# A change to a kernel

A Trainium2 kernel in raw Bass. Each change is traced through the code before it is run; then its result is given, and at the end why.

## The inputs

The reference program's inputs, by name, type and shape:

~~~text
L0_attn_x: float32 [16, 256, 128]
L0_attn_w_q: float32 [128, 1024]
L0_attn_w_k: float32 [128, 1024]
L0_attn_w_v: float32 [128, 2048]
L0_attn_w_a: float32 [128, 16]
L0_attn_w_b: float32 [128, 16]
L0_attn_w_g: float32 [128, 2048]
L0_attn_w_out: float32 [2048, 128]
L0_attn_A_log: float32 [16]
L0_attn_dt_bias: float32 [16]
L0_attn_conv_q: float32 [1024, 4]
L0_attn_conv_k: float32 [1024, 4]
L0_attn_conv_v: float32 [2048, 4]
L0_attn_norm_w: float32 [128]
L0_ffn_gate_w: float32 [8, 128]
L0_ffn_wg: float32 [8, 128, 176]
L0_ffn_wu: float32 [8, 128, 176]
L0_ffn_wd: float32 [8, 176, 128]
L0_ffn_swg: float32 [128, 352]
L0_ffn_swu: float32 [128, 352]
L0_ffn_swd: float32 [352, 128]
~~~

## The kernel

This version passes the check below. Parts that the changes do not touch are left out, as marked.

~~~python
from contextlib import ExitStack
import concourse.bass as bass
from concourse import mybir
F32 = mybir.dt.float32
I32 = mybir.dt.int32
ALU = mybir.AluOpType
ACT = mybir.ActivationFunctionType
AX_X = mybir.AxisListType.X
P = 128
HEADS = 16
DK = 64
DV = 128
TAPS = 4
TILES = 2
TOK = TILES * P
PAD = TAPS - 1
BLOCKS = 2 * HEADS * DK // P
QBLOCKS = BLOCKS // 2
GROUPS = 8
SUPERS = 4
# ... lines 21 to 24 left out
EXPERTS = 8
INTER = 176
UNIT = 2 * INTER
CHUNKS = EXPERTS // 2 + 1
# ... lines 29 to 34 left out
C_ID, C_LE, C_GT, C_YM = 0, 128, 256, 384
C_IND = C_YM + 64 * len(LEVELS)
C_SUB = C_IND + 4 * HEADS - 2
C_END = C_SUB + SUB * SUB
def build_layer(nc, x, w_q, w_k, w_v, w_a, w_b, w_g, w_out, A_log, dt_bias, conv_q, conv_k, conv_v,
                norm_w, gate_w, wg, wu, wd, swg, swu, swd, consts, out):
    batches = x.shape[0]
    with ExitStack() as ctx:
        def sb(name, shape, dt=F32):
            return ctx.enter_context(nc.sbuf_tensor(name, shape, dt))
        def sem(name):
            return ctx.enter_context(nc.semaphore(name))
# ... lines 47 to 50 left out
        w_ab = sb("w_ab", [P, 2 * HEADS])
        w_up1 = sb("w_up1", [P, HID])
        w_up2 = sb("w_up2", [P, HID])
        w_down = sb("w_down", [P, CHUNKS, 3, P])
# ... lines 55 to 57 left out
        dt_row = sb("dt_row", [P, HEADS])
        decay_row = sb("decay_row", [P, HEADS])
        con = sb("con", [P, C_END])
        rank_row = sb("rank_row", [P, EXPERTS])
        ident = con[:, C_ID:C_ID + P]
# ... lines 63 to 68 stand in the diff
        eb = sb("eb", [P, GROUPS, 4, P])
        nt = sb("nt", [P, GROUPS, 4, P])
        inverses = sb("inverses", [P, 2, SUPERS, 8, HALF])
# ... lines 72 to 77 left out
        ktok = sb("ktok", [P, HEADS, DK])
# ... lines 79 to 82 left out
        x2 = sb("x2", [P, TILES, P])
        xn2 = sb("xn2", [P, TILES, P])
# ... lines 85 to 98 left out
        zT = [zTbuf[:, i, :] for i in range(2)]
        hT = hTbuf[:, :]
# ... lines 101 to 122 left out
        def over_cols(v, n):
            return v.unsqueeze(2).broadcast_to([P, v.shape[1], n])
        def over_heads(v, n):
# ... lines 126 to 160 stand in the diff
            if u < len(units):
                out_ += [("up", u)]
            if 1 <= u <= len(units):
                out_ += [("flip", u - 1)]
            if 2 <= u < len(units) + 2:
                out_ += [("down", u - 2)]
            return out_
        def all_expert_steps():
            out_ = []
            for u in range(len(units) + 2):
                if 1 <= u <= len(units):
# ... lines 172 to 179 stand in the diff
                if what == "up":
                    out_ += [("up1", *at), ("up2", *at)]
                elif what == "flip":
                    out_ += [("zT", *at)]
# ... lines 184 to 193 stand in the diff
            order += [("gam", 0), ("norms", 0)] + [("decay", g) for g in range(EARLY_DECAYS)]
# ... lines 195 to 202 stand in the diff
            order += [(k, g) for g in range(4, 8) for k in ("o", "qs")]
            order += [("oT", g) for g in range(4)] + [("attn", 0)]
            order += [("oT", g) for g in range(4, 8)] + [("attn", 1)]
            return order
        def assign(order):
            fill_at, before, last_in, turns, held = {}, {}, {}, [0] * 8, {}
            n = 0
# ... lines 210 to 215 stand in the diff
                b = n % 8
                n += 1
                fill_at[key] = (b, turns[b])
# ... lines 219 to 225 left out
        fill_at, before = {}, {}
        bank_filled = [sem(f"bank_filled{i}") for i in range(8)]
        def bank(*key):
            return banks[fill_at[key][0]]
        def full(*key):
            return bank_filled[fill_at[key][0]]
        def await_fill(eng, *key):
# ... lines 233 to 243 stand in the diff
        sq_ready = sem("sq_ready")
        v_ready = sem("v_ready")
# ... lines 246 to 270 left out
        inv_stored = sem("inv_stored")
        inv_loaded = sem("inv_loaded")
        inv_zeroed = sem("inv_zeroed")
# ... lines 274 to 285 left out
        route_args = sem("route_args")
# ... lines 287 to 292 left out
        out_ready = sem("out_ready")
        out_stored = sem("out_stored")
        dve_step = sem("dve_step")
        conv_step = sem("conv_step")
        norms_read = sem("norms_read")
        x2_done = sem("x2_done")
        zT_used = sem("zT_used")
# ... lines 300 to 306 stand in the diff
            route_args, route_exps, w_exp_ready, sg_ready, sgw_ready, z_ready, zT_ready, out_ready, out_stored,
            dve_step]
# ... lines 309 to 313 left out
        read_by = {
# ... lines 315 to 318 left out
            "Y": lambda n, s: (y_masked, SUPERS * level(n) + s + 1),
            "TY": lambda n, s: (t_ready, SUPERS * level(n) + s + 1),
            "WY": lambda n, s: (w_ready, SUPERS * level(n) + s + 1),
            "Y64": lambda s: (y64_ready, s + 1), "W64": lambda s: (full_ready, s + 1),
# ... lines 323 to 329 stand in the diff
            if key in before:
                what, *at = before[key]
                pe.wait_ge(*read_by[what](*at))
        def sm(i, n=32):
            return small[:, i, 0:TILES * n].rearrange("p (c n) -> p c n", c=TILES)
        ab_arg, ab_exp, abt1, abt2, abt3, abt4 = (sm(i) for i in range(6))
        g_tok, beta_tok, m_tok, b_tok = (sm(6 + i, HEADS) for i in range(4))
# ... lines 337 to 345 left out
        with nc.Block() as block:
            @block.sync
            def _(sp):
# ... lines 349 to 366 left out
                with nc.allow_non_contiguous_dma(reason="the router's weights are small"):
                    for dst, src in loads:
                        sp.dma_start(dst, src).then_inc(weights_in, 16)
                sp.wait_ge(weights_in, 16 * len(loads))
            @block.scalar
            def _(act):
# ... lines 373 to 380 left out
                nc.scalar.activation(decay_row[:, :], decay_row[:, :], ACT.Exp).then_inc(prep_done, 1)
            @block.vector
            def _(dve):
                nc.vector.memset(wexp[:, :, EXPERTS:EXPERTS + 2], 1.0)
                for e in range(EXPERTS):
                    nc.vector.memset(rank_row[:, e:e + 1], float(EXPERTS - e))
                dve.wait_ge(raw_in, 16 * 3)
# ... lines 388 to 396 stand in the diff
            before.clear()
            before.update(found[1])
            def tiles_of_seq(t, b):
                at = slice(b, b + 1) if isinstance(b, int) else bass.ds(b, 1)
                return t[at, :, :].rearrange("o (c p) d -> p (o c) d", p=P)
# ... lines 402 to 409 stand in the diff
                            rows = slice(SUB * k, SUB * (k + 1))
                            sp.dma_start(sub_in[:, k].rearrange("g s t -> s g t"), n_rows[rows, :, rows]).then_inc(sub_stored, 16)
                        sp.wait_ge(sub_stored, 16 * SUBS)
                        sp.dma_start(sub_n, by_partition(sub_in)).then_inc(sub_loaded, 16)
                        sp.wait_ge(sub_solved, 1)
                        sp.dma_start(by_partition(sub_out[1]), sub_w).then_inc(inv_stored, 16)
                        sp.wait_ge(sub_solved, 2)
                        sp.dma_start(by_partition(sub_out[0]), sub_t).then_inc(inv_stored, 16)
                        sp.wait_ge(inv_stored, 32)
                        sp.wait_ge(inv_zeroed, 1)
                        blocks = inverses[:, :, :, :, :].rearrange("p m s i t -> p (m s i) t")
                        for k in range(SUBS):
                            rows = slice(SUB * k, SUB * (k + 1))
                            cols = slice(SUB * k % HALF, SUB * k % HALF + SUB)
                            sp.dma_start(blocks[rows, :, cols], sub_out.rearrange("m g b s t -> (m g) b s t")[:, k]
                                         .rearrange("g s t -> s g t")).then_inc(inv_loaded, 16)
                    if experts:
                        sp.wait_ge(out_ready, TILES)
                        sp.dma_start(tiles_of_seq(out, b_out), xn2[:, :, :]).then_inc(out_stored, 16)
                        sp.wait_ge(out_stored, 16)
                @block.tensor
                def _(pe):
                    T = nc.tensor
                    def mm(o, l, r, start=True, stop=True):
                        return T.matmul(o, l, r, start=start, stop=stop)
                    def experts_input():
# ... lines 436 to 439 left out
                        last.then_inc(full("hT", 0), 1)
# ... lines 441 to 444 left out
                        last.then_inc(full("route", 0), 1)
                    def up(u):
                        k, c = units[u]
                        for what, w in (("up1", w_up1), ("up2", w_up2)):
                            claim(pe, what, u)
                            mm(bank(what, u)[:, 0:UNIT], hT[:, c * P:(c + 1) * P],
                               w[:, UNIT * k:UNIT * (k + 1)]).then_inc(full(what, u), 1)
                    def flip(u):
# ... lines 453 to 455 left out
                        for j in range(3):
                            w = min(P, UNIT - j * P)
                            last = T.transpose(bank("zT", u)[0:w, j * P:(j + 1) * P], zf[u % 2][:, j * P:j * P + w], ident)
                        last.then_inc(full("zT", u), 1)
                    def down(u):
                        k, c = units[u]
# ... lines 462 to 494 stand in the diff
                            last = mm(bank(what, i)[:, TOK * j:TOK * (j + 1)], w[:, (2 * i + j) * P:(2 * i + j + 1) * P], xT[:, :])
                        last.then_inc(full(what, i), 1)
                    def fill_gate(i):
                        c, n = i // 4, i % 4
                        claim(pe, "gate", i)
                        mm(bank("gate", i)[:, :], xT[:, c * P:(c + 1) * P],
                           w_gate[:, 512 * n:512 * (n + 1)]).then_inc(full("gate", i), 1)
# ... lines 502 to 506 left out
                    def decays(g):
                        claim(pe, "decay", g)
# ... lines 509 to 515 stand in the diff
                        pe.wait_ge(sq_ready, j // 2 + 1)
                        at = C_IND + 2 * HEADS - 2 - 2 * j
                        last = mm(bank("norms", 0)[0:2 * HEADS, 0:TOK], con[:, at:at + 2 * HEADS], sq[:, j, :],
# ... lines 519 to 521 left out
                    last.then_inc(full("norms", 0), 1)
# ... lines 523 to 527 left out
                    last.then_inc(full("normsT", 0), 1)
# ... lines 529 to 533 left out
                    for g in range(GROUPS):
                        claim(pe, "kk", g)
                        pe.wait_ge(qk_ready, BLOCKS // 2)
                        for k, h in enumerate(heads_of(g)):
                            kT = head_T(h, g // 4, QBLOCKS)
# ... lines 539 to 546 stand in the diff
                        claim(pe, "qk_", g)
                        for k, h in enumerate(heads_of(g)):
                            last = mm(bank("qk_", g)[:, k * P:(k + 1) * P], head_T(h, g // 4, QBLOCKS), head_T(h, g // 4, 0))
                        last.then_inc(full("qk_", g), 1)
                    def fill_ktok(q):
# ... lines 552 to 554 left out
                        last.then_inc(full("ktok", q), 1)
                    def fill_vt(i):
# ... lines 557 to 561 left out
                        last.then_inc(full("vt", i), 1)
                    def fill_Y(n, s):
                        claim(pe, "Y", n, s)
                        if level(n) == 0:
                            pe.wait_ge(inv_loaded, 16 * SUBS)
                        else:
                            pe.wait_ge(t_ready, SUPERS * (level(n) - 1) + s + 1)
# ... lines 569 to 611 left out
                    def solve(g):
# ... lines 613 to 615 left out
                        if c == 0:
                            pe.wait_ge(r_ready, max(vt_order.index(2 * q), vt_order.index(2 * q + 1)) + 1)
# ... lines 618 to 621 left out
                        last.then_inc(full("y", g), 1)
                    def attend(g):
                        claim(pe, "o", g)
                        pe.wait_ge(p_ready, qk_order.index(g) + 1)
# ... lines 626 to 628 left out
                        last.then_inc(full("o", g), 1)
                    def read_state(what, g, block0):
                        claim(pe, what, g)
                        pe.wait_ge(state_ready, (g - 4) // 2 + 1)
                        for k, h in enumerate(heads_of(g)):
# ... lines 634 to 639 stand in the diff
                        claim(pe, "state", q)
                        pe.wait_ge(ktok_ready, q + 1)
# ... lines 642 to 645 left out
                        last.then_inc(full("state", q), 1)
# ... lines 647 to 655 left out
                    for c in range(TILES):
                        for g in range(4 * c, 4 * c + 4):
# ... lines 658 to 661 left out
                            last.then_inc(full("oT", g), 1)
# ... lines 663 to 668 left out
                        last.then_inc(full("attn", c), 1)
                @block.scalar
                def _(act):
                    A = nc.scalar
                    def copy_hT():
                        await_fill(act, "hT", 0)
                        A.activation(hT, bank("hT", 0)[:, 0:TOK], ACT.Copy).then_inc(hT_ready, 1)
                    def route_exp():
                        act.wait_ge(route_args, 1)
                        A.activation(rt[1], rt[0], ACT.Exp).then_inc(route_exps, 1)
                    def silu_up(u):
                        await_fill(act, "up1", u)
                        if u >= 2:
                            await_fill(act, "zT", u - 2)
                        A.activation(zf[u % 2], bank("up1", u)[:, 0:UNIT], ACT.Silu).then_inc(sg_ready, 1)
                    def copy_zT(u):
                        await_fill(act, "zT", u)
                        if u >= 2:
                            act.wait_ge(zT_used, u - 1)
                        A.activation(zT[u % 2][:, 0:2 * P], bank("zT", u)[:, 0:2 * P], ACT.Copy)
# ... lines 689 to 694 stand in the diff
                        for what, *at in all_expert_steps():
                            if what == "up":
                                silu_up(*at)
                            elif what == "flip":
                                copy_zT(*at)
# ... lines 700 to 709 stand in the diff
                            last = A.activation(dst[:, 2 * i + j, :], bank(what, i)[:, TOK * j:TOK * (j + 1)], ACT.Copy,
                                                scale=taps[:, first_block + 2 * i + j, TAPS - 1:TAPS])
                        last.then_inc(done, 1)
                    def silu_gate(i):
                        c, n = i // 4, i % 4
                        await_fill(act, "gate", i)
                        A.activation(sgate[:, c, 4 * n:4 * n + 4, :].rearrange("p h d -> p (h d)"), bank("gate", i)[:, :],
                                     ACT.Silu).then_inc(sgate_ready, 1)
                    def silu_qk(i):
                        act.wait_ge(conv_done, i + 1)
                        v = qkT[:, 2 * i:2 * i + 2, :]
                        A.activation(v, v, ACT.Silu).then_inc(qk_ready, 1)
                        act.wait_ge(qk_ready, i + 1)
                        A.activation(sq[:, 2 * i:2 * i + 2, :], v, ACT.Square).then_inc(sq_ready, 1)
# ... lines 724 to 731 left out
                    def decay_exp(g):
                        await_fill(act, "decay", g)
# ... lines 734 to 748 left out
                    for what, *at in merges(experts):
# ... lines 750 to 761 left out
                        elif what == "vt":
# ... lines 763 to 766 left out
                            await_fill(act, "vt", *at)
                            A.activation(vr[:, c, 4 * n:4 * n + 4, :].rearrange("p h d -> p (h d)"), bank("vt", *at)[:, :],
                                         ACT.Copy).then_inc(v_ready, 1)
                        elif what == "Y64":
                            s, = at
                            await_fill(act, "Y64", s)
                            A.activation(ymid[HALF:P, s, :, :].rearrange("p i t -> p (i t)"), bank("Y64", s)[HALF:P, :],
                                         ACT.Copy).then_inc(y64_ready, 1)
                        elif what == "W64":
                            s, = at
                            await_fill(act, "W64", s)
                            A.activation(nt[0:HALF, 2 * s:2 * s + 2, :, HALF:P].rearrange("p a k t -> p (a k) t"),
                                         bank("W64", s)[0:HALF, :].rearrange("p (i t) -> p i t", i=8),
                                         ACT.Copy).then_inc(full_ready, 1)
                    def copy_y(g):
                        await_fill(act, "y", g)
                        A.activation(by_group(ysol, g), bank("y", g)[:, :].rearrange("p (k d) -> p k d", k=4),
                                     ACT.Copy).then_inc(y_ready, 1)
                    def copy_o(g):
                        await_fill(act, "o", g)
                        A.activation(by_group(vr, g), bank("o", g)[:, :].rearrange("p (k d) -> p k d", k=4),
                                     ACT.Copy).then_inc(o_copied, 1)
                    def squares(g):
                        scratch = tinv[:, g % 4].rearrange("p i t -> p (i t)")
                        for k, h in enumerate(heads_of(g)):
# ... lines 792 to 799 stand in the diff
                                     ACT.Copy).then_inc(state_ready, 1)
                    for g in range(4):
# ... lines 802 to 806 left out
                    def copy_oT(g):
                        await_fill(act, "oT", g)
                        A.activation(oT[:, g, :, :].rearrange("p k t -> p (k t)"), bank("oT", g)[:, :],
                                     ACT.Copy).then_inc(oT_ready, 1)
# ... lines 811 to 816 left out
                def _(dve):
                    V = nc.vector
                    steps = [0]
                    def link(ins):
                        steps[0] += 1
                        ins.then_inc(dve_step, 1)
                        dve.wait_ge(dve_step, steps[0])
# ... lines 824 to 830 left out
                    def layernorm(src, dst, done):
                        for c in range(TILES):
                            V.bn_stats(stats[:, c, 0:6], src[:, c, :]).then_inc(dve_step, 1)
                        steps[0] += TILES
                        dve.wait_ge(dve_step, steps[0])
                        for c in range(TILES):
                            V.bn_aggr(mv[:, c, :], stats[:, c, 0:6]).then_inc(dve_step, 1)
                        steps[0] += TILES
                        dve.wait_ge(dve_step, steps[0])
                        var, rstd, tmp = nw1[:, 0:TILES], nw1[:, 8:8 + TILES], nw1[:, 16:16 + TILES]
                        link(V.tensor_scalar(var, mv[:, :, 1], LN_EPS, None, ALU.add))
                        rsqrt(rstd, var, tmp)
                        for c in range(TILES):
                            last = V.tensor_scalar(dst[:, c, :], src[:, c, :], mv[:, c, 0:1], rstd[:, c:c + 1],
                                                   ALU.subtract, ALU.mult)
                        last.then_inc(done, 1)
# ... lines 847 to 850 left out
                    def route_logits():
                        await_fill(dve, "route", 0)
                        logits = bank("route", 0)[:, 0:TILES * EXPERTS].rearrange("p (c e) -> p c e", c=TILES)
                        row_max(rtmax, logits)
                        V.tensor_tensor(rt[0], logits, over_cols(rtmax, EXPERTS), ALU.subtract).then_inc(route_args, 1)
# ... lines 856 to 875 left out
                    def expert_unit(u):
                        await_fill(dve, "up2", u)
                        dve.wait_ge(sgw_ready, u + 1)
# ... lines 879 to 886 stand in the diff
                        route_weights()
                        for u in range(len(units)):
                            expert_unit(u)
                        expert_outputs()
# ... lines 891 to 905 stand in the diff
                        for d in range(1, TAPS):
                            for j in range(2):
# ... lines 908 to 917 left out
                                    ins.then_inc(step, 1)
                    def conv_qk(i):
# ... lines 920 to 949 stand in the diff
                    dve.wait_ge(norms_read, 1)
                    rsqrt(rs_qk, z_qk, sm(16))
# ... lines 952 to 954 left out
                    V.tensor_tensor(b_tok, b_tok, beta_tok, ALU.mult).then_inc(b_ready, 1)
# ... lines 956 to 958 left out
                    for g in range(GROUPS):
# ... lines 960 to 962 left out
                        await_fill(dve, "kk", g)
# ... lines 964 to 989 left out
                    def weigh_qk(g):
                        dve.wait_ge(kscale_ready, 4)
                        await_fill(dve, "qk_", g)
                        V.tensor_tensor(eb[:, g], bank("qk_", g)[:, :].rearrange("p (k t) -> p k t", k=4), eb[:, g],
                                        ALU.mult).then_inc(p_ready, 1)
                    for what, *at in merges(experts):
# ... lines 996 to 998 left out
                        elif what == "qk_":
                            weigh_qk(*at)
                        elif what == "weigh":
# ... lines 1002 to 1007 stand in the diff
                            await_fill(dve, "ktok", q)
                            V.tensor_tensor(ktok[:, 8 * q:8 * q + 8, :], bank("ktok", q)[:, :].rearrange("p (h d) -> p h d", h=8),
                                            over_cols(kscale[:, 8 * q:8 * q + 8], DK), ALU.mult).then_inc(ktok_ready, 1)
                        elif what == "Y":
                            n, s = at
                            mask = con[:, C_YM + HALF * level(n):C_YM + HALF * (level(n) + 1)]
                            await_fill(dve, "Y", n, s)
                            V.tensor_tensor(ymid[:, s], as_halves(bank("Y", n, s)[:, :]), over_heads(mask, 8),
                                            ALU.mult).then_inc(y_masked, 1)
                        elif what == "TY":
                            n, s = at
                            await_fill(dve, "TY", n, s)
                            V.tensor_tensor(tinv[:, s], as_halves(bank("TY", n, s)[:, :]), tinv[:, s], ALU.add)\
                                .then_inc(t_ready, 1)
                        elif what == "WY":
                            n, s = at
                            await_fill(dve, "WY", n, s)
# ... lines 1025 to 1027 left out
                            else:
                                for lo in (0, HALF):
                                    r = slice(lo, lo + HALF)
                                    last = V.tensor_tensor(
# ... lines 1032 to 1037 stand in the diff
                        for k, h in enumerate(heads_of(g)):
                            last = V.scalar_tensor_tensor(out=vr[:, 1, h, :], in0=bank("ks", g)[:, k * P:(k + 1) * P],
                                                          scalar=neg_gamma[:, h:h + 1], in1=vr[:, 1, h, :],
                                                          op0=ALU.mult, op1=ALU.add)
                        last.then_inc(r1_ready, 1)
                    for g in range(4):
                        dve.wait_ge(squares_ready, g + 1)
                        V.tensor_reduce(out=by_group(o_ssq, g), in_=winv[:, g].rearrange("p i t -> p (i t)")
                                        .rearrange("p (k d) -> p k d", k=4), axis=AX_X, op=ALU.add).then_inc(sums_ready, 1)
# ... lines 1047 to 1058 left out
                    def gate(g):
# ... lines 1060 to 1068 left out
                    for g in range(4, 8):
                        await_fill(dve, "qs", g)
# ... lines 1071 to 1079 left out
                    if experts:
                        dve.wait_ge(out_ready, TILES)
                    for c in range(TILES):
                        await_fill(dve, "attn", c)
                        V.tensor_tensor(x2[:, c, :], bank("attn", c)[:, 0:P], xin[:, c, :], ALU.add).then_inc(x2_done, 1)
                @block.gpsimd
                def _(pool):
                    G = nc.gpsimd
                    def expert_units():
                        pool.wait_ge(w_exp_ready, 1)
                        for u, (k, c) in enumerate(units):
                            pool.wait_ge(sg_ready, u + 1)
# ... lines 1092 to 1106 stand in the diff
                    for g in range(GROUPS):
                        if g >= 2:
                            pool.wait_ge(B_ready, g - 1)
# ... lines 1110 to 1113 left out
                    for j, i in enumerate(vt_order):
# ... lines 1115 to 1117 left out
                        G.tensor_tensor(v, v, over_cols(m_tok[:, c, 4 * n:4 * n + 4], DV), ALU.mult).then_inc(r_ready, 1)
# ... lines 1119 to 1122 left out
                                        ALU.mult).then_inc(squares_ready, 1)
            nc.all_engine_barrier()
            nums = sorted(s.num for s in loop_sems)
# ... lines 1126 to 1135 stand in the diff
    j = np.arange(P)[None, :]
    r, t = np.arange(P)[:, None] % HALF, np.arange(HALF)[None, :]
    parts = [i == j, i <= j, i > j]
    for n in LEVELS:
        parts.append((r // (2 * n) == t // (2 * n)) & (r // n % 2 == 1) & (t // n % 2 == 0))
    at = np.arange(4 * HEADS - 2)[None, :]
# ... lines 1142 to 1164 left out
~~~

## The check

Each version is built for the chip and then run in the instruction-level simulator with its race detector on. The run must end, and the outputs must be finite and agree with the reference within bounds. A version can fail by a data race, a semaphore race, a deadlock, NaN or inf, wrong values, a read of memory that it has not written, or a refusal by the build. The simulator fills memory that was never written with NaN and refuses most reads of bytes that still belong to an earlier tile.

## Change 1, to the kernel above

~~~diff
--- before.py
+++ after.py
@@ -63,6 +63,7 @@
         le_mask = con[:, C_LE:C_LE + P]
         gt_mask = con[:, C_GT:C_GT + P]
         xin = sb("xin", [P, TILES, P])
+        xnext = sb("xnext", [P, TILES, P])
         xn = sb("xn", [P, TILES, P])
         xT = sb("xT", [P, TOK])
         qkT = sb("qkT", [P, BLOCKS, TOK])
@@ -126,35 +127,38 @@
             return v.unsqueeze(1).broadcast_to([P, n, v.shape[1]])
         banks = [ctx.enter_context(nc.psum_tensor(f"bank{i}", [P, 512], F32)) for i in range(8)]
         units = [(k, c) for k in range(CHUNKS) for c in range(TILES)]
-        UNITS_AHEAD = 3
         EARLY_DECAYS = 3
         def merges(experts):
             pairs = []
             for n in LEVELS:
                 pairs += [[("Y", n, s), ("Y", n, s + 1)] for s in range(0, SUPERS, 2)]
                 pairs += [[("TY", n, s), ("WY", n, s)] for s in range(SUPERS)]
-            after = [[("vt", 0)], [("vt", 4)], [("v", 4)], [("vt", 1)], [("v", 5)], [("vt", 5), ("qk_", 4)], [("v", 6), ("qk_", 5)],
-                     [("qk_", 6), ("qk_", 7)], [("v", 7), ("vt", 2)], [("vt", 6), ("qk_", 0)], [("qk_", 1), ("ktok", 0)],
-                     [("ktok", 1)]]
+            after = [[("vt", 0)], [("vt", 4)], [("v", 4)], [("vt", 1)], [("v", 5)], [("vt", 5), ("qk_", 4)], [("v", 6)],
+                     [], [("v", 7), ("vt", 2)], [("vt", 6)], [("qk_", 5), ("qk_", 6), ("ktok", 0)], [("ktok", 1)]]
+            experts_after = {0: 2, 1: 3, 2: 4, 3: 5, 4: 6, 6: 7, 7: 8, 9: 9}
+            order = [("v", 0)]
             if experts:
-                order = [("v", 0), ("up", 0), ("v", 1)] + expert_steps(1)[:1] + [("weigh", 0)] + expert_steps(1)[1:]
-                for u in range(2, UNITS_AHEAD + 1):
-                    order += [("v", u), ("weigh", u - 1)] + expert_steps(u)
-            else:
-                order = [("v", i) for i in range(4)]
+                order += [("up", 0), ("weigh", 0)]
+            order += [("v", 1)] + (expert_steps(1) if experts else []) + [("v", 2), ("v", 3)]
+            if experts:
+                order += [("weigh", 1)]
+            order += [("gate", i) for i in range(4, GROUPS)]
+            due = None
             for i, (pair, extra) in enumerate(zip(pairs, after)):
-                u = UNITS_AHEAD + 1 + i
                 order += [pair[0]]
-                if experts and u <= len(units):
-                    order += [("weigh", u - 1)]
+                if experts and due is not None:
+                    order += [("weigh", due)]
+                    due = None
                 order += [pair[1]]
-                if experts:
-                    order += expert_steps(u)
+                if experts and i in experts_after:
+                    due = experts_after[i]
+                    order += expert_steps(due)
                 order += extra
-                if experts and u == len(units) + 2:
-                    order += [("outputs",)]
-            order += [("Y64", s) for s in range(SUPERS)] + [("gate", 4), ("vt", 3), ("gate", 5), ("qk_", 2), ("vt", 7)]
-            order += [("W64", 0), ("gate", 6), ("W64", 1), ("W64", 2), ("gate", 7), ("W64", 3), ("qk_", 3)]
+            order += [("Y64", s) for s in range(SUPERS)]
+            if experts:
+                order += expert_steps(len(units)) + expert_steps(len(units) + 1)
+            order += [("vt", 3), ("vt", 7)] + ([("outputs",)] if experts else []) + [("norm_next",)]
+            order += [("W64", 0), ("qk_", 7), ("W64", 1), ("qk_", 0), ("W64", 2), ("qk_", 1), ("W64", 3), ("qk_", 2), ("qk_", 3)]
             return order
         def expert_steps(u):
             out_ = []
@@ -172,8 +176,8 @@
                     out_ += [("weigh", u - 1)]
                 out_ += expert_steps(u)
             return out_
-        qk_order = [g for what, g, *_ in merges(False) if what == "qk_"]
-        vt_order = [i for what, i, *_ in merges(False) if what == "vt"]
+        qk_order = [at[0] for what, *at in merges(False) if what == "qk_"]
+        vt_order = [at[0] for what, *at in merges(False) if what == "vt"]
         def banks_of(steps):
             out_ = []
             for what, *at in steps:
@@ -184,10 +188,12 @@
                 elif what not in ("down", "weigh"):
                     out_ += [(what, *at)]
             return out_
-        def fill_order(attention, experts):
+        def fill_order(attention, experts, opening):
             if not attention:
-                return [("hT", 0), ("route", 0)] + [("down_", c) for c in range(TILES)] + banks_of(all_expert_steps())
-            order = ([("hT", 0), ("route", 0)] if experts else []) + [("xT", 0), ("ab", 0)]
+                if opening:
+                    return [("xT", 0), ("ab", 0)]
+                return [("hT", 0), ("route", 0)] + [("down_", 0)] + banks_of(all_expert_steps())
+            order = [("hT", 0), ("route", 0)] if experts else []
             order += [("qk", i) for i in range(4)]
             for i in range(4):
                 order += [("gate", i), ("qk", 4 + i)]
@@ -195,8 +201,10 @@
             order += [("normsT", 0)] + [("decay", g) for g in range(EARLY_DECAYS, GROUPS)]
             order += [("kk", g) for g in range(GROUPS)]
             if experts:
-                order += [("down_", c) for c in range(TILES)]
+                order += [("down_", 0)]
             order += banks_of(merges(experts))
+            if opening:
+                order += [("xT", 0), ("ab", 0)]
             order += [("y", g) for g in range(4)] + [("state", q) for q in range(2)]
             order += [("ks", g) for g in range(4, 8)] + [("o", g) for g in range(4)]
             order += [("y", g) for g in range(4, 8)]
@@ -210,6 +218,7 @@
             for key in order:
                 if key[0] == "outputs":
                     held = {}
+                if key[0] in ("outputs", "norm_next"):
                     continue
                 while n % 8 in held:
                     n += 1
@@ -233,11 +242,11 @@
             b, t = fill_at[key]
             eng.wait_ge(bank_filled[b], t + 1)
         x_loaded = sem("x_loaded")
+        x_kept = sem("x_kept")
         x_normed = sem("x_normed")
         xT_ready = sem("xT_ready")
         ab_args = sem("ab_args")
         ab_exps = sem("ab_exps")
-        g_ready = sem("g_ready")
         tap3_done = sem("tap3_done")
         conv_done = sem("conv_done")
         qk_ready = sem("qk_ready")
@@ -300,7 +309,7 @@
         w_part = sem("w_part")
         loop_sems = bank_filled + [squares_ready, sums_ready,
             v_tap3, v_conv_step, v_conv_done, vT_ready, norm_copied, sub_stored, sub_loaded, sub_solved,
-            inv_stored, inv_loaded, inv_zeroed, conv_step, norms_read, x2_done, zT_used, w_part, x_loaded, x_normed, xT_ready, ab_args, ab_exps, g_ready, tap3_done, conv_done, qk_ready, sq_ready,
+            inv_stored, inv_loaded, inv_zeroed, conv_step, norms_read, x2_done, zT_used, w_part, x_loaded, x_normed, xT_ready, ab_args, ab_exps, x_kept, tap3_done, conv_done, qk_ready, sq_ready,
             v_ready, gm_ready, gamma_ready, decay_ready, b_ready, bm_ready, B_ready, nt_ready,
             w_ready, t_ready, y_masked, p_ready, kscale_ready, ktok_ready, y64_ready, full_ready, r_ready, r1_ready,
             y_ready, state_ready, o_copied, o_ready, o_squares, sgate_ready, gated, oT_ready, x2_normed, hT_ready,
@@ -323,7 +332,7 @@
             "y": lambda g: (y_ready, g + 1), "state": lambda q: (state_ready, q + 1), "o": lambda g: (o_copied, g + 1),
             "ks": lambda g: (r1_ready, g - 3), "qs": lambda g: (o_ready, g - 3), "gate": lambda i: (sgate_ready, i + 1),
             "oT": lambda g: (oT_ready, g + 1), "attn": lambda c: (x2_done, c + 1), "hT": lambda i: (hT_ready, 1),
-            "route": lambda i: (route_args, 1), "down_": lambda c: (out_ready, c + 1),
+            "route": lambda i: (route_args, 1), "down_": lambda i: (out_ready, TILES),
             "up1": lambda u: (sg_ready, u + 1), "up2": lambda u: (z_ready, u + 1), "zT": lambda u: (zT_ready, u + 1),
         }
         def claim(pe, *key):
@@ -388,9 +397,9 @@
                 nc.vector.tensor_scalar(w_o[:, :, :], w_o[:, :, :], norm_col[:, 0:1], None, ALU.mult)
                 dve.wait_ge(prep_done, 1)
                 nc.vector.tensor_scalar(decay_row[:, :], decay_row[:, :], -1.0, None, ALU.mult)
-        def turn_of(b_in, b_out):
-            attention, experts = b_in is not None, b_out is not None
-            order = fill_order(attention, experts)
+        def turn_of(b_in, b_out, b_next):
+            attention, experts, opening = b_in is not None, b_out is not None, b_next is not None
+            order = fill_order(attention, experts, opening)
             found = assign(order)
             fill_at.clear()
             fill_at.update(found[0])
@@ -402,8 +411,13 @@
             with nc.Block() as block:
                 @block.sync
                 def _(sp):
+                    if opening:
+                        if attention:
+                            sp.wait_ge(x_kept, 1)
+                        sp.dma_start(xnext[:, :, :], tiles_of_seq(x, b_next)).then_inc(x_loaded, 16)
+                        if not attention:
+                            sp.wait_ge(x_loaded, 16)
                     if attention:
-                        sp.dma_start(xin[:, :, :], tiles_of_seq(x, b_in)).then_inc(x_loaded, 16)
                         sp.wait_ge(nt_ready, GROUPS)
                         n_rows = nt[:, :, :, :].rearrange("p g k t -> p (g k) t")
                         for k in range(SUBS):
@@ -462,33 +476,36 @@
                         pe.wait_ge(zT_ready, u + 1)
                         for j in range(3):
                             w = min(P, UNIT - j * P)
-                            last = mm(bank("down_", c)[:, 0:P], zT[u % 2][0:w, j * P:(j + 1) * P], w_down[0:w, k, j, :],
-                                      start=(k == 0 and j == 0), stop=(k == CHUNKS - 1 and j == 2))
-                        if k == CHUNKS - 1:
-                            last.then_inc(full("down_", c), 1)
+                            last = mm(bank("down_", 0)[:, c * P:(c + 1) * P], zT[u % 2][0:w, j * P:(j + 1) * P], w_down[0:w, k, j, :],
+                                      start=(u == 0 and j == 0), stop=(u == len(units) - 1 and j == 2))
+                        if u == len(units) - 1:
+                            last.then_inc(full("down_", 0), 1)
                         else:
                             last.then_inc(zT_used, 1)
                     fill = {"up": up, "flip": flip, "down": down}
+                    def opening_products():
+                        claim(pe, "xT", 0)
+                        pe.wait_ge(x_normed, 1)
+                        for c in range(TILES):
+                            last = T.transpose(bank("xT", 0)[:, c * P:(c + 1) * P], xn[:, c, :], ident)
+                        last.then_inc(full("xT", 0), 1)
+                        claim(pe, "ab", 0)
+                        pe.wait_ge(xT_ready, 1)
+                        for c in range(TILES):
+                            last = mm(bank("ab", 0)[:, 32 * c:32 * (c + 1)], xT[:, c * P:(c + 1) * P], w_ab[:, :])
+                        last.then_inc(full("ab", 0), 1)
+                    if not attention and opening:
+                        opening_products()
+                        return
                     if not attention:
                         experts_input()
-                        for c in range(TILES):
-                            claim(pe, "down_", c)
+                        claim(pe, "down_", 0)
                         for what, *at in all_expert_steps():
                             if what in fill:
                                 fill[what](*at)
                         return
                     if experts:
                         experts_input()
-                    claim(pe, "xT", 0)
-                    pe.wait_ge(x_normed, 1)
-                    for c in range(TILES):
-                        last = T.transpose(bank("xT", 0)[:, c * P:(c + 1) * P], xn[:, c, :], ident)
-                    last.then_inc(full("xT", 0), 1)
-                    claim(pe, "ab", 0)
-                    pe.wait_ge(xT_ready, 1)
-                    for c in range(TILES):
-                        last = mm(bank("ab", 0)[:, 32 * c:32 * (c + 1)], xT[:, c * P:(c + 1) * P], w_ab[:, :])
-                    last.then_inc(full("ab", 0), 1)
                     def project(what, i, w):
                         claim(pe, what, i)
                         for j in range(2):
@@ -509,7 +526,6 @@
                         pe.wait_ge(gm_ready, g + 1)
                         mm(bank("decay", g)[:, :], gt_mask, gm[g % 2].rearrange("p h t -> p (h t)")).then_inc(full("decay", g), 1)
                     claim(pe, "gam", 0)
-                    pe.wait_ge(g_ready, 1)
                     mm(bank("gam", 0)[:, 0:HEADS], le_mask, g_tok[:, 1, :]).then_inc(full("gam", 0), 1)
                     claim(pe, "norms", 0)
                     for j in range(BLOCKS):
@@ -539,8 +555,7 @@
                             last = mm(bank("kk", g)[:, k * P:(k + 1) * P], kT, kT)
                         last.then_inc(full("kk", g), 1)
                     if experts:
-                        for c in range(TILES):
-                            claim(pe, "down_", c)
+                        claim(pe, "down_", 0)
                     def fill_v(i):
                         project("v", i, w_val)
                     def fill_qk(g):
@@ -634,6 +649,8 @@
                             po = DK * (h % 2)
                             last = mm(bank(what, g)[:, k * P:(k + 1) * P], head_T(h, 1, block0), state[po:po + DK, h // 2, :])
                         last.then_inc(full(what, g), 1)
+                    if opening:
+                        opening_products()
                     for g in range(4):
                         solve(g)
                     for q in range(2):
@@ -689,6 +706,16 @@
                         w = UNIT - 2 * P
                         A.activation(zT[u % 2][0:w, 2 * P:3 * P], bank("zT", u)[0:w, 2 * P:3 * P],
                                      ACT.Copy).then_inc(zT_ready, 1)
+                    def copy_xT():
+                        await_fill(act, "xT", 0)
+                        A.activation(xT[:, :], bank("xT", 0)[:, 0:TOK], ACT.Copy).then_inc(xT_ready, 1)
+                    def decay_beta_exp():
+                        act.wait_ge(ab_args, 1)
+                        A.activation(ab_exp, ab_arg, ACT.Exp, scale=-1.0).then_inc(ab_exps, 1)
+                    if not attention and opening:
+                        copy_xT()
+                        decay_beta_exp()
+                        return
                     if not attention:
                         copy_hT()
                         route_exp()
@@ -700,10 +727,6 @@
                         return
                     if experts:
                         copy_hT()
-                    await_fill(act, "xT", 0)
-                    A.activation(xT[:, :], bank("xT", 0)[:, 0:TOK], ACT.Copy).then_inc(xT_ready, 1)
-                    act.wait_ge(ab_args, 1)
-                    A.activation(ab_exp, ab_arg, ACT.Exp, scale=-1.0).then_inc(ab_exps, 1)
                     def newest_tap(what, i, dst, first_block, done):
                         await_fill(act, what, i)
                         for j in range(2):
@@ -792,8 +815,12 @@
                             last = A.activation(scratch[:, k * DV:(k + 1) * DV], vr[:, g // 4, h, :], ACT.Square,
                                                 accum_out=o_ssq[:, g // 4, h:h + 1])
                         last.then_inc(o_squares, 1)
+                    if opening:
+                        copy_xT()
                     for g in range(4):
                         copy_y(g)
+                        if g == 1 and opening:
+                            decay_beta_exp()
                     for q in range(2):
                         await_fill(act, "state", q)
                         A.activation(state[:, 4 * q:4 * q + 4, :].rearrange("p j d -> p (j d)"), bank("state", q)[:, :],
@@ -879,8 +906,43 @@
                         V.tensor_tensor(zf[u % 2], bank("up2", u)[:, 0:UNIT], zf[u % 2], ALU.mult).then_inc(z_ready, 1)
                     def expert_outputs():
                         for c in range(TILES):
-                            await_fill(dve, "down_", c)
-                            V.tensor_tensor(xn2[:, c, :], bank("down_", c)[:, 0:P], x2[:, c, :], ALU.add).then_inc(out_ready, 1)
+                            await_fill(dve, "down_", 0)
+                            V.tensor_tensor(xn2[:, c, :], bank("down_", 0)[:, c * P:(c + 1) * P], x2[:, c, :], ALU.add).then_inc(out_ready, 1)
+                    def normalise_next():
+                        dve.wait_ge(x_loaded, 16)
+                        layernorm(xnext, xn, x_normed)
+                    lin = sm(2)[:, :, 0:HEADS]
+                    def decay_beta_args():
+                        await_fill(dve, "ab", 0)
+                        ab = bank("ab", 0)[:, 0:64].rearrange("p (c n) -> p c n", c=TILES)
+                        link(V.tensor_tensor(lin, ab[:, :, 0:HEADS], over_heads(dt_row[:, :], TILES), ALU.add))
+                        V.tensor_copy(ab_arg[:, :, HEADS:], ab[:, :, HEADS:])
+                        V.scalar_tensor_tensor(out=ab_arg[:, :, 0:HEADS], in0=lin, scalar=-1.0, in1=lin, op0=ALU.mult,
+                                               op1=ALU.max).then_inc(ab_args, 1)
+                    def decay_beta():
+                        dve.wait_ge(ab_exps, 1)
+                        e_a, e_b = ab_exp[:, :, 0:HEADS], ab_exp[:, :, HEADS:]
+                        t1, t2, t3 = (sm(i)[:, :, 0:HEADS] for i in (3, 4, 5))
+                        tb = sm(3)[:, :, HEADS:]
+                        link(V.tensor_scalar(tb, e_b, 1.0, None, ALU.add))
+                        link(V.reciprocal(tb, tb))
+                        link(V.tensor_scalar(beta_tok, tb, 2.0, None, ALU.mult))
+                        link(V.tensor_scalar(t1, e_a, 2.0, None, ALU.add))
+                        link(V.reciprocal(t1, t1))
+                        link(V.tensor_tensor(t1, t1, e_a, ALU.mult))
+                        link(V.tensor_tensor(t2, t1, t1, ALU.mult))
+                        link(V.tensor_scalar(t3, t2, 1.0 / 17, None, ALU.mult))
+                        for k in (15, 13, 11, 9, 7, 5, 3):
+                            link(V.scalar_tensor_tensor(out=t3, in0=t3, scalar=1.0 / k, in1=t2, op0=ALU.add, op1=ALU.mult))
+                        link(V.scalar_tensor_tensor(out=t3, in0=t3, scalar=1.0, in1=t1, op0=ALU.add, op1=ALU.mult))
+                        link(V.tensor_scalar(lin, lin, 0.0, None, ALU.max))
+                        link(V.scalar_tensor_tensor(out=t3, in0=t3, scalar=2.0, in1=lin, op0=ALU.mult, op1=ALU.add))
+                        V.tensor_tensor(g_tok, t3, over_heads(decay_row[:, :], TILES), ALU.mult)
+                    if not attention and opening:
+                        normalise_next()
+                        decay_beta_args()
+                        decay_beta()
+                        return
                     if not attention:
                         layernorm(x2, xn2, x2_normed)
                         route_logits()
@@ -891,15 +953,6 @@
                         return
                     if experts:
                         layernorm(x2, xn2, x2_normed)
-                    dve.wait_ge(x_loaded, 16)
-                    layernorm(xin, xn, x_normed)
-                    await_fill(dve, "ab", 0)
-                    ab = bank("ab", 0)[:, 0:64].rearrange("p (c n) -> p c n", c=TILES)
-                    lin = sm(2)[:, :, 0:HEADS]
-                    link(V.tensor_tensor(lin, ab[:, :, 0:HEADS], over_heads(dt_row[:, :], TILES), ALU.add))
-                    V.tensor_copy(ab_arg[:, :, HEADS:], ab[:, :, HEADS:])
-                    V.scalar_tensor_tensor(out=ab_arg[:, :, 0:HEADS], in0=lin, scalar=-1.0, in1=lin, op0=ALU.mult,
-                                           op1=ALU.max).then_inc(ab_args, 1)
                     def conv(what, i, dst, first_block, tap3, step, done):
                         await_fill(dve, what, i)
                         dve.wait_ge(tap3, i + 1)
@@ -920,30 +973,10 @@
                         conv("qk", i, qkT, 0, tap3_done, conv_step, conv_done)
                     def conv_v(i):
                         conv("v", i, vT, BLOCKS, v_tap3, v_conv_step, v_conv_done)
-                    conv_qk(0)
-                    conv_qk(1)
-                    dve.wait_ge(ab_exps, 1)
-                    e_a, e_b = ab_exp[:, :, 0:HEADS], ab_exp[:, :, HEADS:]
-                    t1, t2, t3 = (sm(i)[:, :, 0:HEADS] for i in (3, 4, 5))
-                    tb = sm(3)[:, :, HEADS:]
-                    link(V.tensor_scalar(tb, e_b, 1.0, None, ALU.add))
-                    link(V.reciprocal(tb, tb))
-                    link(V.tensor_scalar(beta_tok, tb, 2.0, None, ALU.mult))
-                    link(V.tensor_scalar(t1, e_a, 2.0, None, ALU.add))
-                    link(V.reciprocal(t1, t1))
-                    link(V.tensor_tensor(t1, t1, e_a, ALU.mult))
-                    link(V.tensor_tensor(t2, t1, t1, ALU.mult))
-                    link(V.tensor_scalar(t3, t2, 1.0 / 17, None, ALU.mult))
-                    for k in (15, 13, 11, 9, 7, 5, 3):
-                        link(V.scalar_tensor_tensor(out=t3, in0=t3, scalar=1.0 / k, in1=t2, op0=ALU.add, op1=ALU.mult))
-                    link(V.scalar_tensor_tensor(out=t3, in0=t3, scalar=1.0, in1=t1, op0=ALU.add, op1=ALU.mult))
-                    link(V.tensor_scalar(lin, lin, 0.0, None, ALU.max))
-                    link(V.scalar_tensor_tensor(out=t3, in0=t3, scalar=2.0, in1=lin, op0=ALU.mult, op1=ALU.add))
-                    V.tensor_tensor(g_tok, t3, over_heads(decay_row[:, :], TILES), ALU.mult).then_inc(g_ready, 1)
-                    if experts:
-                        route_logits()
-                    for i in range(2, BLOCKS // 2):
+                    for i in range(BLOCKS // 2):
                         conv_qk(i)
+                        if experts and i == 0:
+                            route_logits()
                     await_fill(dve, "normsT", 0)
                     V.tensor_scalar(z_qk, bank("normsT", 0)[:, 0:64].rearrange("p (c n) -> p c n", c=TILES), L2_EPS, None,
                                     ALU.add).then_inc(norms_read, 1)
@@ -1002,6 +1035,8 @@
                             expert_unit(*at)
                         elif what == "outputs":
                             expert_outputs()
+                        elif what == "norm_next" and opening:
+                            normalise_next()
                         elif what == "ktok":
                             q, = at
                             dve.wait_ge(inv_stored, 32)
@@ -1032,6 +1067,9 @@
                                         nt[r, 2 * s:2 * s + 2, :, lo:lo + HALF].rearrange("p a k t -> p (a k) t"),
                                         as_halves(bank("WY", n, s)[r, :]), winv[r, s], ALU.add)
                                 last.then_inc(w_ready, 1)
+                    if opening:
+                        decay_beta_args()
+                        decay_beta()
                     for g in range(4, 8):
                         await_fill(dve, "ks", g)
                         dve.wait_ge(r_ready, GROUPS)
@@ -1092,15 +1130,16 @@
                             z = zf[u % 2].rearrange("p (e i) -> p e i", e=2)
                             G.tensor_tensor(z, z, over_cols(wexp[:, c, 2 * k:2 * k + 2], INTER), ALU.mult).then_inc(sgw_ready, 1)
                     if not attention:
-                        expert_units()
+                        if experts:
+                            expert_units()
                         return
+                    G.tensor_copy(xin[:, :, :], xnext[:, :, :]).then_inc(x_kept, 1)
                     G.memset(inverses[:, :, :, :, :], 0.0).then_inc(inv_zeroed, 1)
                     def keep_later(g):
                         if g >= 2:
                             await_fill(pool, "decay", g - 2)
                         G.tensor_tensor(gm[g % 2], over_heads(le_mask, 4), over_cols(by_group(g_tok, g), P),
                                         ALU.mult).then_inc(gm_ready, 1)
-                    pool.wait_ge(g_ready, 1)
                     for g in range(GROUPS):
                         keep_later(g)
                     pool.wait_ge(b_ready, 1)
@@ -1126,10 +1165,12 @@
             assert nums == list(range(nums[0], nums[-1] + 1))
             nc.sync.sem_clear(range(nums[0], nums[-1] + 1))
             nc.all_engine_barrier()
-        turn_of(0, None)
-        with nc.Fori(1, batches) as b:
-            turn_of(b, b - 1)
-        turn_of(None, batches - 1)
+        turn_of(None, None, 0)
+        turn_of(0, None, 1)
+        with nc.Fori(1, batches - 1) as b:
+            turn_of(b, b - 1, b + 1)
+        turn_of(batches - 1, batches - 2, None)
+        turn_of(None, batches - 1, None)
 def layout_constants():
     import numpy as np
     i = np.arange(P)[:, None]
~~~

### Trace

1. The diff in order:
   - SBUF gains `xnext` [128,2,128] fp32.
   - `merges` is re-sequenced: `experts_after`, gates 4..7 moved forward, new key `norm_next`.
   - `qk_order` and `vt_order` unpack differently.
   - `fill_order` gains `opening`, one `down_` key instead of two, and xT/ab after the merges.
   - `assign` skips `norm_next`.
   - Semaphore `x_kept` enters and `g_ready` leaves.
   - `read_by["down_"]` becomes `(out_ready, TILES)`.
   - SP loads `xnext` for the next sequence.
   - PE `down` accumulates both tiles in one bank, and `opening_products` is added.
   - ACT gets `copy_xT` and `decay_beta_exp` after the merges or in the opening turn.
   - DVE gets `normalise_next`, `decay_beta_args` and `decay_beta`, and `route_logits` moves after conv 0.
   - Pool copies `xnext` to `xin`.
   - The turns become opening, (0,-,1), loop 1..batches-2, (last), experts only.

2. Merge list length. Each level gives 2+4 pairs. Both the old and new `after` hold 12 entries, so the zip covers the same pairs. The qk_ entries run 4 (i=5), 5, 6 (i=10), 7, 0, 1, 2, 3, which is all eight. The vt entries run 0,4,1,5,2,6,3,7, and v runs 0..7 ascending. None depends on `experts`, so `qk_order` from `merges(False)` gives right `p_ready` counts. The tuple `("norm_next",)` would break `g, *_` unpacking; `at[0] for what, *at ... if what == ...` handles it.

3. Expert steps, with 10 units.
   - Before the pairs: up 0, weigh 0, up 1, flip 0, weigh 1.
   - i=0 emits steps(2): up 2, flip 1, down 0. i=1 weighs 2, then steps(3). i=4 emits steps(6), and i=5 weighs 6.
   - i=6 emits steps(7), i=7 weighs 7 then steps(8), i=8 weighs 8, i=9 emits steps(9), i=10 weighs 9.
   - After Y64: flip 9, down 8, down 9.
   
   Each weigh u precedes flip u, so `z_ready` is obtainable. Each unit appears once. An up2 bank waits for its weigh at most a few fills later: up1 6, up2 6, zT 5, v 5, Y, then weigh 6. That is under the seven-bank rotation.

4. Can `zT_used` miscount? `down` now increments it for u=0..8, nine times. `copy_zT(9)` waits for 8, which downs 0..7 supply. down 8 and flip 9 sit in steps(10), flip first. The extra ninth increment has no printed waiter. It closes.

5. One `down_` bank, two tiles. `start=(u == 0 and j == 0)` sets the flag once, on columns 0..127. The Trainium skill's PSUM page says such a matmul clears the bits of the whole 2 KiB bank. Unit 1 writes columns 128..255 with start false; the bits are clear, so its j=0 overwrites and later ones add. All zT matmuls use 128 output partitions, so every quadrant is covered. No second start reaches the held bank. `full("down_",0)` rises once, at u=9, matching one turn. DVE reads both slices after it, and the next fill waits `out_ready` 2. Both outputs are issued on DVE before the last qk_ weighs (7, 0, 1, 2, 3), so no cycle forms.

6. Bank order after the merges. The last fills are W64 0, qk_7, W64 1, qk_0, W64 2, qk_1, W64 3, qk_2, qk_3, then xT, ab. If no skip falls among them, xT reuses the bank of qk_7, ab that of W64 1, y0 that of qk_0, ks4 that of xT, ks5 that of ab. PE calls `opening_products()` before `solve`, the same order. The `read_by` lines for xT and ab are left out.

7. Does the new chain deadlock? Pool copies first, then `x_kept`=1, then SP issues the load to `x_loaded`=16. DVE normalises inside the merges, giving `x_normed`=1. PE transposes, ACT `copy_xT` follows its merges, and PE fills ab. DVE `decay_beta_args` follows its merges. ACT does `copy_y(0)`, `copy_y(1)`, then waits `ab_args`. Those y fills need PE `solve` and Pool's `r_ready`; no printed wait there depends on DVE after its merges. `ab_exps` then releases DVE before ks. No cycle.

8. Is `xnext` overwritten while Pool reads it? `sp.wait_ge(x_kept, 1)` precedes the DMA. DVE reads it after the full 16 from a single DMA. `xin` is read at attn. In the last attention turn nobody waits `x_kept`, but Pool's later `gm_ready` increments gate PE decays and hence DVE. The path holds.

9. Are xT and xn overwritten under readers? All qk, gate and v projections are PE instructions ahead of the xT transposes, and matmuls complete in program order. ACT awaits that fill before writing `xT`. The transposes reading `xn` lie in the previous turn, behind the barrier. `stats`, `mv` and `nw1` have DVE uses in the printed lines, with `dve_step` waits after each write.

10. `g_ready` removal. Readers are PE gam and Pool `keep_later`, now in the turn after the write. The last `g_tok` write has no increment. Does the barrier cover completion? The old final instruction, the attn add with `x2_done`, also had no printed later waiter, yet its semaphore is cleared after the barrier and `x2` is read next turn; the working kernel therefore needs that barrier to cover DVE completion. Write-after-read inside the turn: Pool's eight `gm_ready` precede decay 7, kk follows on PE, and DVE awaits kk before rewriting `g_tok`. Readers of `beta_tok` in left-out lines cannot be checked.

11. DVE intermediates. `lin`, `t1`, `t2`, `t3`, `tb` are each `link`ed before being read. `ab_arg`'s copy precedes the incrementing instruction on the strict FIFO engine. `sm(0)`..`sm(5)` keep their old roles; other users are not printed.

12. Opening turn: SP loads and waits 16, DVE normalises, PE fills xT then ab, ACT copies, DVE finishes. Pool returns at once because `experts` is false. The following turn finds `xnext`, `xT`, `g_tok` and `beta_tok` written.

13. Moved gates and route. `sgate_ready` counts stay 0..7 in order. `xT` still holds the present sequence, and `sgate` is already live from gate 0. `route_logits` after conv 0 frees the route bank earlier, before qk5 needs it.

14. Loop and build. b runs 1..batches-2, so b+1 stays in bounds and outputs b-1 cover 0..batches-3; the last two turns add batches-2 and batches-1. `x_kept` replaces `g_ready` in the semaphore list, keeping numbers contiguous. `xnext` adds 1024 bytes per partition; the total cannot be formed. The Pool copy is SBUF to SBUF, legal.

15. Weighing: no printed line yields a fault. The riskiest new accesses are the shared `down_` bank, closed by the single start at `u == 0 and j == 0`, and the early `g_tok` rewrite, closed by the kk fill. Residual risk lies in space and unprinted aliases. The forecast is a pass.

Verdict before the run: it passes the check (chance of passing: 80 in 100).

### Result

The version passed the check.

## Why change 1 passed

A near version deadlocked:

~~~text
DeadlockException: Deadlock detected!
simulate(): machine quiescent with 64 timeline(s) still parked — deadlock:
  core 0 I-2372: parked on SemWait { wait: SyncWait { sync_type: semaphore, id: 125, ant_name: Some("nt_ready"), wait_mode: sem_ge_imm, wait_value: Some(8), wait_reg: None }, receive_overhead_ns: 0 }
  core 0 I-2427: parked on SemWait { wait: SyncWait { sync_type: semaphore, id: 159, ant_name: Some("route_args"), wait_mode: sem_ge_imm, wait_value: Some(1), wait_reg: None }, receive_overhead_ns: 29 }
[cut]
~~~

From that version to this one:

~~~diff
--- before.py
+++ after.py
@@ -976,6 +976,6 @@
                     for i in range(BLOCKS // 2):
                         conv_qk(i)
-                    if experts:
-                        route_logits()
+                        if experts and i == 0:
+                            route_logits()
                     await_fill(dve, "normsT", 0)
                     V.tensor_scalar(z_qk, bank("normsT", 0)[:, 0:64].rearrange("p (c n) -> p c n", c=TILES), L2_EPS, None,
~~~

The place most easily broken is where `route_logits()` sits in the DVE queue. With experts, the order opens hT, route, qk 0 to 3, gate 0, qk 4, gate 1, qk 5. At eight banks, `b = n % 8` puts route at n=1 and qk 5 at n=9, both in bank 1. PE's claim for qk 5 then waits on `"route": lambda i: (route_args, 1)`, and `route_logits()` supplies that increment.

`if experts and i == 0:` inside the loop runs it after `conv_qk(0)`, which needs only qk 0, filled before qk 5. The claim can therefore be met.

The near version calls it after all eight convolutions (`BLOCKS // 2` = 8). `conv_qk(5)` awaits the qk 5 fill, PE cannot issue that fill before `route_args` reaches 1, and DVE raises it only after `conv_qk(7)`. This is a cycle.

The message shows a wait for `route_args` at 1, likely PE's claim, though ACT's `route_exp` waits for the same value. The `nt_ready` wait at 8 matches SP's `sp.wait_ge(nt_ready, GROUPS)`, a consequence. The engine names are not in the message.

The rule comes from the code: a bank's reader must not stand behind a wait for that bank's next fill. Behaviour on a chip: not run.

The trace in hindsight. Step 13 decided it: `route_logits` after conv 0 frees the bank "before qk5 needs it", which is the pair on which the near version likely stuck. It did not spell out the cycle, and step 15 ranked other places as riskiest.

Step 3 is false at "v 5, Y, then weigh 6": pair i=5 opens with `("TY", n, 3)`, so the fill is TY; the count of fills stands.

Step 13 is false at "`sgate_ready` counts stay 0..7": the claims wait for i + 1, so 1 to 8.

Steps 6, 10 and 11 rested partly on left-out lines, and step 10 inferred that the barrier covers DVE completion. The pass settles the space doubt, since the version was built for the chip, and it settles for the simulator, not the chip, the left-out readers of `beta_tok` and the `sm` slots.

To carry over. When a bank's reader is moved in an in-order engine's program, find the next fill that rotates into that bank and check that no wait ahead of the reader on its engine needs that fill.
